# A change to a kernel

A Trainium2 kernel in raw Bass. Each change is traced through the code before it is run; then its result is given, and at the end why.

## The inputs

The reference program's inputs, by name, type and shape:

~~~text
x: float32 [64, 2048, 24, 12]
L0_conv_pe_w: float32 [2048, 768]
L0_conv_pe_b: float32 [768]
L0_conv_ln_g: float32 [768]
L0_conv_ln_b: float32 [768]
L0_conv_in_w: float32 [768, 3072]
L0_conv_conv_w: float32 [1536, 1, 3]
L0_conv_conv_b: float32 [1536]
L0_conv_A_log: float32 [1536, 16]
L0_conv_xproj_w: float32 [1536, 80]
L0_conv_dtproj_w: float32 [48, 1536]
L0_conv_dtproj_b: float32 [1536]
L0_conv_D_param: float32 [1536]
L0_conv_out_w: float32 [1536, 2048]
L1_conv_pe_w: float32 [2048, 768]
L1_conv_pe_b: float32 [768]
L1_conv_ln_g: float32 [768]
L1_conv_ln_b: float32 [768]
L1_conv_in_w: float32 [768, 3072]
L1_conv_conv_w: float32 [1536, 1, 3]
L1_conv_conv_b: float32 [1536]
L1_conv_A_log: float32 [1536, 16]
L1_conv_xproj_w: float32 [1536, 80]
L1_conv_dtproj_w: float32 [48, 1536]
L1_conv_dtproj_b: float32 [1536]
L1_conv_D_param: float32 [1536]
L1_conv_out_w: float32 [1536, 2048]
L2_conv_pe_w: float32 [2048, 768]
L2_conv_pe_b: float32 [768]
L2_conv_ln_g: float32 [768]
L2_conv_ln_b: float32 [768]
L2_conv_in_w: float32 [768, 3072]
L2_conv_conv_w: float32 [1536, 1, 3]
L2_conv_conv_b: float32 [1536]
L2_conv_A_log: float32 [1536, 16]
L2_conv_xproj_w: float32 [1536, 80]
L2_conv_dtproj_w: float32 [48, 1536]
L2_conv_dtproj_b: float32 [1536]
L2_conv_D_param: float32 [1536]
L2_conv_out_w: float32 [1536, 2048]
L3_conv_pe_W: float32 [2048, 768]
L3_conv_pe_b: float32 [768]
L3_conv_ln_g: float32 [768]
L3_conv_ln_b: float32 [768]
L3_conv_in_W: float32 [768, 3072]
L3_conv_conv_w: float32 [1536, 1, 3]
L3_conv_conv_b: float32 [1536]
L3_conv_xproj_W: float32 [1536, 80]
L3_conv_dt_W: float32 [48, 1536]
L3_conv_dt_b: float32 [1536]
L3_conv_A_log: float32 [1536, 16]
L3_conv_D_param: float32 [1536]
L3_conv_out_W: float32 [1536, 2048]
~~~

## The kernel

This version passes the check below. Parts that the changes do not touch are left out, as marked.

~~~python
from contextlib import ExitStack
import numpy as np
import concourse.bass as bass
from concourse import mybir
ALU = mybir.AluOpType
ACT = mybir.ActivationFunctionType
AX = mybir.AxisListType
F32 = mybir.dt.float32
P = 128
LAYERS = 4
B, C, H, W = 64, 2048, 24, 12
PIX = H * W
G3 = 3
T = G3 * G3
HID, INNER, STATE, RANK = 768, 1536, 16, 48
EPS = 1e-5
GN_GROUPS = 32
CJ = C // P
KH = HID // P
KI = INNER // P
DBC = RANK + 2 * STATE
HALVES = 2
HB = B // HALVES
TOK = HB * T
QB = 4
QG = B // QB
HG = HB // QB
CHUNKS = 4
JC = CJ // CHUNKS
CHUNK = JC * TOK
PACK = JC * QB * T
NQ = 4
NS = STATE // NQ
NDA, NST = 2, 4
STEPS = KI * NQ
MB = 4
NZ = 4
MT = 4
XB = QB
FREE = 1
V_PEB, V_G, V_B = 0, KH, 2 * KH
V_CW = 3 * KH
V_CB = V_CW + 3 * KI
V_DTB = V_CB + KI
V_D = V_DTB + KI
V_A = V_D + KI
NV = V_A + KI * STATE
C_ID, C_BLK, C_ONE = 0, P, 2 * P
C_RS, C_PS, C_LE, C_EN, C_IE = (3 * P + T * n for n in range(5))
NC = 3 * P + 5 * T
def interpolation(n_out):
    src = np.clip((np.arange(n_out) + 0.5) * (G3 / n_out) - 0.5, 0.0, G3 - 1.0)
    i0 = np.minimum(np.floor(src).astype(int), G3 - 1)
    i1 = np.minimum(i0 + 1, G3 - 1)
    r = np.zeros((n_out, G3))
    r[np.arange(n_out), i0] += 1 - (src - i0)
    r[np.arange(n_out), i1] += src - i0
    return r
def constants():
    u = np.array([[1.0, 1, 1], [1, 0, -1], [1, -2, 1]])
    n1 = (u * u).sum(1)
    ry, rx = interpolation(H), interpolation(W)
    gy = ((ry @ u.T) ** 2).sum(0)
    gx = ((rx @ u.T) ** 2).sum(0)
    py = np.kron(np.eye(G3), np.ones((1, H // G3))) / (H // G3)
    px = np.kron(np.eye(G3), np.ones((1, W // G3))) / (W // G3)
    ly = np.array([(py @ ry @ u[k]) @ u[k] / n1[k] for k in range(G3)])
    lx = np.array([(px @ rx @ u[k]) @ u[k] / n1[k] for k in range(G3)])
    e = np.sqrt(np.outer(gy, gx)).ravel()
    lam = np.outer(ly, lx).ravel()
    n = np.outer(n1, n1).ravel()
    con = np.zeros((P, NC), np.float32)
    con[:, C_ID:C_ID + P] = np.eye(P)
    lanes = P // GN_GROUPS
    con[:, C_BLK:C_BLK + P] = np.kron(np.eye(GN_GROUPS), np.ones((lanes, lanes)))
    con[:, C_ONE:C_ONE + P] = 1.0 / HID
    con[:, C_RS:C_RS + T] = 1 / e
    con[:, C_PS:C_PS + T] = e / (lam * n * (PIX // T))
    con[:, C_LE:C_LE + T] = lam / e
    con[:, C_EN:C_EN + T] = e / n
    con[:, C_IE:C_IE + T] = 1 / e
    rmat = np.kron(ry, rx).T
    spread = np.zeros((2 * QB * T, 2 * QB, PIX), np.float32)
    for i in range(2 * QB):
        spread[i * T:(i + 1) * T, i] = rmat
    return con, spread
BACK_STEP = [0, 1, 2, 4, 5, 6, 7, 9, 10, 11, 12, 13, 14, 15, 17, 18]
CHUNK_STEP = [BACK_STEP[c * JC + JC - 1] + 1 for c in range(CHUNKS)]
SUM_STEP = [n + 1 for n in CHUNK_STEP]
GN_STEP = SUM_STEP[-1] + 1
VEC_STEP = GN_STEP
PE_STEP = [GN_STEP + n for n in (2, 3, 4, 5, 7, 8)]
LN_STEP = PE_STEP[-1] + 1
IN_STEP = [LN_STEP + n for n in (3, 4, 5, 6, 8, 9, 10, 11, 11, 12, 12, 13)]
TANH_STEP = IN_STEP[-1] + 1
XP_STEP = TANH_STEP + 1
DT_STEP = [[XP_STEP + 1, 6, 19][m // MT] for m in range(KI)]
Z_STEP = [n for n in (3, 8, 16, GN_STEP + 1, GN_STEP + 6, LN_STEP + 7) for _ in range(2)]
assert DT_STEP[0] < STEPS - 1
GATE_STEP = 2
assert all((m - NZ + 1) * NQ + GATE_STEP < n < (m + 1) * NQ + GATE_STEP - 1 for m, n in enumerate(Z_STEP))
def on(n, steps):
    return [i for i, at in enumerate(steps) if at == n]
class Plan:
    def __init__(self, back, here, front):
        self.steps = []
        for n in range(STEPS):
            todo = []
            if back:
                todo += [("out", j) for j in on(n, BACK_STEP)]
            if here:
                todo += [("dt", m) for m in on(n, DT_STEP) if m >= MT]
            if front:
                todo += [("pe", m) for m in on(n, PE_STEP)]
                todo += [("in", i) for i in on(n, IN_STEP)]
                todo += [("xp", i) for i in range(2) if n == XP_STEP]
                todo += [("dt", m) for m in on(n, DT_STEP) if m < MT]
            if here:
                todo += [("z", m) for m in on(n, Z_STEP)]
            self.steps.append(todo)
        every = [e for todo in self.steps for e in todo]
        self.product = {e: i for i, e in enumerate(e for e in every if e[0] != "xp")}
        self.chunks = [e for e in every if e[0] in ("out", "pe", "xp") or (e[0] in ("in", "z") and e[1] % 2 == 0)]
        self.chunk = {e: i for i, e in enumerate(self.chunks)}
        assert len(self.chunks) % 2 == 0
FIRST, SLOT_0, MIDDLE, SLOT_LAST, ENDING = (Plan(*which) for which in (
    (False, False, True), (False, True, True), (True, True, True), (True, True, False), (True, False, False)))
ROUND = 2 * len(MIDDLE.product), 2 * len(MIDDLE.chunks)
assert ROUND[0] % MB == 0
class Order:
    def __init__(self, eng, sem):
        self.eng, self.sem, self.base, self.k = eng, sem, 0, 0
    def done(self, ins):
        ins.then_inc(self.sem, 1)
        self.k += 1
    def wait(self):
        self.eng.wait_ge(self.sem, self.base + self.k)
    def link(self, ins):
        self.done(ins)
        self.wait()
    def loop(self, start, end, per):
        return _OrderLoop(self, start, end, per)
class _OrderLoop:
    def __init__(self, order, start, end, per):
        self.o, self.start, self.end, self.per = order, start, end, per
    def __enter__(self):
        o = self.o
        self.base, self.k = o.base, o.k
        self.fori = o.eng.Fori(self.start, self.end)
        i = self.fori.__enter__()
        o.base, o.k = self.base + self.k + (i - self.start) * self.per, 0
        return i
    def __exit__(self, *e):
        o = self.o
        if e[0] is None:
            assert o.k == self.per, (o.k, self.per)
        self.fori.__exit__(*e)
        o.base, o.k = self.base, self.k + (self.end - self.start) * self.per
def functionals(dve, o, S, M, ct, out, tmp, freed=None):
    a0, a1, a2, d0, d1, d2, m01, m23, a01, aw, dw, mdiff, msum = tmp
    for g, (a, d) in enumerate(((a0, d0), (a1, d1), (a2, d2))):
        o.done(dve.tensor_tensor(a, S[g], S[5 - g], ALU.add))
        o.done(dve.tensor_tensor(d, S[g], S[5 - g], ALU.subtract))
    o.done(dve.tensor_tensor(m01, M[0], M[1], ALU.add))
    o.done(dve.tensor_tensor(m23, M[2], M[3], ALU.add))
    o.wait()
    ins = dve.tensor_tensor(a01, a0, a1, ALU.add)
    if freed:
        ins.then_inc(freed[0], 1)
    else:
        o.done(ins)
    o.done(dve.scalar_tensor_tensor(aw, a1, 0.25, a0, ALU.mult, ALU.add))
    o.done(dve.tensor_tensor(out[3], d0, d1, ALU.add))
    o.done(dve.scalar_tensor_tensor(dw, d1, 0.75, d0, ALU.mult, ALU.add))
    o.done(dve.tensor_tensor(mdiff, m23, m01, ALU.subtract))
    o.done(dve.tensor_tensor(msum, m23, m01, ALU.add))
    o.wait()
    if freed:
        dve.wait_ge(*freed)
    o.done(dve.tensor_tensor(out[0], a01, a2, ALU.add))
    o.done(dve.scalar_tensor_tensor(out[4], a2, -2.0, a01, ALU.mult, ALU.add))
    o.done(dve.scalar_tensor_tensor(a0, a2, -1.25, aw, ALU.mult, ALU.add))
    o.done(dve.scalar_tensor_tensor(d0, d2, 0.25, dw, ALU.mult, ALU.add))
    o.wait()
    o.done(dve.scalar_tensor_tensor(out[2], mdiff, 3 * ct, a0, ALU.mult, ALU.add))
    o.done(dve.scalar_tensor_tensor(out[1], msum, -ct, d0, ALU.mult, ALU.add))
    o.wait()
FUNCTIONALS = 20
def to_points(dve, o, src, dst):
    o.done(dve.tensor_tensor(dst(0), src(0), src(2), ALU.add))
    o.done(dve.scalar_tensor_tensor(dst(1), src(2), -2.0, src(0), ALU.mult, ALU.add))
    o.wait()
    o.link(dve.tensor_tensor(dst(2), dst(0), src(1), ALU.subtract))
    o.link(dve.tensor_tensor(dst(0), dst(0), src(1), ALU.add))
def to_modes(dve, o, src, dst):
    o.done(dve.tensor_tensor(dst(0), src(0), src(2), ALU.add))
    o.done(dve.tensor_tensor(dst(1), src(0), src(2), ALU.subtract))
    o.wait()
    o.link(dve.scalar_tensor_tensor(dst(2), src(1), -2.0, dst(0), ALU.mult, ALU.add))
    o.link(dve.tensor_tensor(dst(0), dst(0), src(1), ALU.add))
def along_x(buf, n):
    v = buf[:, 0:n * T].rearrange("p (r k) -> p r k", k=G3)
    return lambda k: v[:, :, k]
def along_y(buf, n):
    v = buf[:, 0:n * T].rearrange("p (r y x) -> p r y x", y=G3, x=G3)
    return lambda k: v[:, :, k, :]
# ... lines 207 to 245 left out
        def _(sp):
            sp.dma_start(con[:], con_d).then_inc(con_full, 16)
            def load(image, i):
                sp.dma_start(xb[:, i, :], xv[bass.ds(image, 1)].rearrange("o p n -> (o p) n")).then_inc(x_full[i], 16)
            for i in range(XB):
                load(i, i)
            with sp.Fori(0, QG - 1) as g:
                for i in range(XB):
                    read = 2 * FREE + g * QB + i + 1
                    sp.wait_ge(x_moments, read)
                    sp.wait_ge(ysum_full, read)
                    load((g + 1) * QB + i, i)
# ... lines 258 to 275 left out
        def _(pe):
            pe.wait_ge(con_full, 16)
            with pe.Fori(0, QG) as g:
                for i in range(QB):
                    pe.wait_ge(x_full[i], (g + 1) * 16)
                    pe.wait_ge(ysum_full, 2 * FREE + g * QB + i - 1)
                    v = xb[:, i, :].rearrange("p (c jg k w) -> p c jg k w", c=CHUNKS, k=4, w=W)
                    for c in range(CHUNKS):
                        for k in range(4):
                            ins = pe.matmul(sums[:, i % 2, c, 0:JC * 6 * W], con[:, C_ID:C_ID + P], v[:, c, :, k, :],
                                            start=(k == 0), stop=(k == 3))
                    ins.then_inc(x_summed, 1)
# ... lines 288 to 305 left out
            def square(g):
                act.wait_ge(staged, g + 1)
                act.activation(sq_r[:], stage[:, 0].rearrange("p j b k -> p (j b k)"), ACT.Square).then_inc(r_squared, 1)
# ... lines 309 to 321 left out
            def image(g, i):
                dve.wait_ge(x_full[i], (g + 1) * 16)
                vm = xb[:, i, :].rearrange("p (j g k w) -> p j g k w", g=6, k=4, w=W)[:, :, 1:5]
                bb = [row_b[:, n, :].rearrange("p (j g w) -> p j g w", g=4, w=W) for n in range(2)]
                o.done(dve.tensor_tensor(bb[0], vm[:, :, :, 3, :], vm[:, :, :, 0, :], ALU.subtract))
                dve.tensor_tensor(bb[1], vm[:, :, :, 2, :], vm[:, :, :, 1, :], ALU.subtract).then_inc(x_moments, 1)
                o.wait()
                dve.wait_ge(x_moments, 2 * FREE + g * QB + i + 1)
                o.done(dve.scalar_tensor_tensor(ymom[:, i, :], row_b[:, 0, :], 3.0, row_b[:, 1, :], ALU.mult, ALU.add))
                o.wait()
            def temps(buf, moments, n):
                v = [buf[:, i, :] for i in range(9)] + [row_b[:, 0, 0:n]] + [moments[:, i * n:(i + 1) * n] for i in range(3)]
                return v[0:8] + v[10:13] + v[8:10]
# ... lines 335 to 358 left out
                def spread(v, n):
                    return v.unsqueeze(1).unsqueeze(1).broadcast_to([P, QB, CJ, n])
# ... lines 361 to 384 left out
def layers(nc, sb, ps, sem, con_d, vec_d, pe_d, in_d, xp_d, dt_d, out_d, pr_d, s_d, bc_d, cperp):
# ... lines 386 to 395 left out
    hid = sb("hid", [P, 2, KH * TOK], F32)
    zs = sb("zs", [P, NZ, TOK], F32)
    dbc = sb("dbc", [DBC, TOK], F32)
    softp = sb("softp", [P, MT * TOK], F32)
    bc = sb("bc", [P, 2 * STATE, TOK], F32)
    dA = sb("dA", [P, NDA, NS * TOK], F32)
# ... lines 402 to 409 left out
    tok2 = ld[:, 2 * CHUNK:2 * CHUNK + KH * TOK]
    mm_ps = ps("mm_ps", [P, MB, 512], F32)
    y_ps = ps("y_ps", [P, 2, 512], F32)
    gm_ps = ps("gm_ps", [P, 512], F32)[:, 0:HB]
# ... lines 414 to 422 left out
    bc_stored = sem("bc_stored")
    bc_full = [sem(f"bc_full{q}") for q in range(NQ)]
    mm_done = sem("mm_done")
    mm_free = [sem(f"mm_free{i}") for i in range(MB)]
    p_sum, r_sum, r_sq = sem("p_sum"), sem("r_sum"), sem("r_sq")
    ge_done = sem("ge_done")
# ... lines 429 to 434 left out
    xs_mid, conv_tanh, u_ready = sem("xs_mid"), sem("conv_tanh"), sem("u_ready")
    z_tanh = sem("z_tanh")
    xp_done, dbc_ready = sem("xp_done"), sem("dbc_ready")
    dtw_full = sem("dtw_full")
# ... lines 439 to 450 left out
    LAST = LAYERS * HALVES - 1
    GROUPS = KI // MT
    def chunk4(buf):
        return buf.rearrange("p (g j n) -> p g j n", j=JC, n=QB * T)
    class Slot:
        def __init__(self, plan, s, l, h, before, rounds, back, here, front):
            self.plan, self.s, self.l, self.h = plan, s, l, h
            self.products, self.chunks = before[0], before[1] // 2 + rounds * ROUND[1] // 2
            self.rounds, self.uses = rounds * ROUND[0], rounds * (ROUND[0] // MB)
            self.back, self.here, self.front = back, here, front
        def made(self, *e):
            return self.rounds + self.products + self.plan.product[e] + 1
        def bank(self, *e):
            n = self.products + self.plan.product[e]
            return n % MB, self.uses + n // MB
        def used(self, *e):
            n = self.products + self.plan.product[e]
            return [self.uses + (n + MB - k) // MB for k in range(MB)]
        def weights(self, *e):
            n = self.plan.chunk[e]
            return n % 2, self.chunks + n // 2 + 1
    def each_slot(run, loop):
        def after(*plans):
            return sum(len(p.product) for p in plans), sum(len(p.chunks) for p in plans)
        start = (FIRST, SLOT_0)
        run(Slot(FIRST, -1, None, 1, (0, 0), 0, None, None, 0))
        run(Slot(SLOT_0, 0, 0, 0, after(FIRST), 0, None, 0, 0))
        with loop(0, LAYERS - 1) as l:
            run(Slot(MIDDLE, l * 2 + 1, l, 1, after(*start), l, l, l, l + 1))
            run(Slot(MIDDLE, l * 2 + 2, l + 1, 0, after(*start, MIDDLE), l, l, l + 1, l + 1))
        run(Slot(SLOT_LAST, LAST, LAYERS - 1, 1, after(*start), LAYERS - 1, LAYERS - 1, LAYERS - 1, None))
        run(Slot(ENDING, LAST + 1, None, 0, after(*start, SLOT_LAST), LAYERS - 1, LAYERS - 1, None, None))
    def row(w, l, chunk):
        w = w[l] if isinstance(l, int) else w[bass.ds(l, 1)].rearrange("a c p n -> (a c) p n")
        return w[chunk]
    with nc.Block() as block:
        @block.sync
        def _(sp):
            def finished(t, e):
                kind, i = e
                if kind == "xp":
                    return xp_done, 2 * (t.s + 1) + i + 1
                return mm_done, t.made(kind, i + (kind in ("in", "z")))
            def run(t):
                plan = t.plan
                for n, e in enumerate(plan.chunks):
                    kind, i = e
                    if e == ("xp", 0):
# ... lines 499 to 513 left out
        def _(pool):
            pool.dma_start(con[:], con_d).then_inc(con_full, 16)
            def move(dst, src):
                pool.sem_inc(pool_steps, 1)
                return pool.dma_start(dst, src)
            def load_s(h, c):
                move(lds[:, c % 2, :], s_d[h, c]).then_inc(s_full[c % 2], 16)
            def load_pr(h, c):
                for a, buf in ((1, ldp[c % 2]), (0, ldr[c % 2])):
                    move(buf.rearrange("p (g n) -> p g n", n=PACK),
                         pr_d[h * HG:(h + 1) * HG, :, a, c * PACK:(c + 1) * PACK].rearrange("g p n -> p g n")
                         ).then_inc(pr_full[c % 2], 16)
            def state(t, s, h):
# ... lines 527 to 539 left out
                for c in range(CHUNKS):
                    if t.back is not None:
                        for k, uses in enumerate(t.used("out", c * JC + JC - 1)):
                            pool.wait_ge(mm_free[k], FREE + uses)
                        move(s_d[h, c], lds[:, c % 2, :]).then_inc(s_stored[c % 2], 16)
                        pool.wait_ge(s_stored[c % 2], ((s - 2) * 2 + c // 2 + 1) * 16)
# ... lines 546 to 552 left out
            def spread(s, h):
                pool.wait_ge(dbc_ready, s + 1)
                move(bc_d[h], dbc[RANK:DBC, :]).then_inc(bc_stored, 16)
                pool.wait_ge(bc_stored, (s + 1) * 16)
                for q in range(NQ):
                    if not isinstance(s, int) or s > 0:
                        pool.wait_ge(sc_ready, s * STEPS - NQ + q + 1)
                    for a in range(2):
                        r = slice(a * STATE + q * NS, a * STATE + (q + 1) * NS)
                        move(bc[:, r, :], bc_d[h, r, :].unsqueeze(0).broadcast_to([P, NS, TOK])).then_inc(bc_full[q], 16)
            def run(t):
                state(t, t.s + 1, 1 - t.h)
                if t.front is not None:
                    spread(t.s + 1, 1 - t.h)
            each_slot(run, pool.Fori)
        @block.tensor
        def _(pe):
# ... lines 570 to 575 left out
            def product(t, e, ksteps, lhs, rhs):
                k, uses = t.bank(*e)
                pe.wait_ge(mm_free[k], FREE + uses)
                for n in range(ksteps):
                    ins = pe.matmul(mm_ps[:, k, 0:TOK], lhs(n), rhs(n), start=(n == 0), stop=(n == ksteps - 1))
                ins.then_inc(mm_done, 1)
            def weights(t, *e):
                k, uses = t.weights(*e)
                pe.wait_ge(w_full[k], uses * 16)
                return wring[:, k, :]
# ... lines 586 to 620 left out
            def norm_sums(s, h, n):
                for c in on(n, SUM_STEP):
                    pe.wait_ge(p_sum, s * CHUNKS + c + 1)
                    pv = xy[:, h, c * CHUNK:(c + 1) * CHUNK].rearrange("p (g j b k) -> p g j b k", j=JC, b=QB, k=T)
# ... lines 625 to 632 left out
                    ins.then_inc(ge_done, 1)
                for when, src, there in ((LN_STEP + 1, tok, tok_biased), (LN_STEP + 2, tok2, tok_sq)):
                    if n == when:
                        pe.wait_ge(there, s + 1)
# ... lines 637 to 640 left out
            def state_sum(s, n):
                m, q = n // NQ, n % NQ
                if q == 0:
                    pe.wait_ge(y_free[m % 2], FREE + s * (KI // 2) + m // 2)
                pe.wait_ge(sc_ready, s * STEPS + n + 1)
                for t in range(NS // 2):
                    ins = pe.matmul(y_ps[:, m % 2, 0:TOK], ident, st[:, n % NST, t * TOK:(t + 1) * TOK],
                                    start=(q == 0 and t == 0), stop=(q == NQ - 1 and t == NS // 2 - 1))
                ins.then_inc(sc_used[n % NST], 1)
            def run(t):
                for n in range(STEPS):
                    if t.front is not None:
                        norm_sums(t.s + 1, 1 - t.h, n)
                    for e in t.plan.steps[n]:
                        project(t, e)
                    if t.here is not None and n > 0:
                        state_sum(t.s, n - 1)
                if t.here is not None:
                    state_sum(t.s, STEPS - 1)
            each_slot(run, pe.Fori)
        @block.scalar
        def _(act):
            o = Order(act, own_a)
            def step_sizes(t, s, h, g):
                if g == 0:
                    act.wait_ge(u_ready, s + 1)
                for m in range(g * MT, (g + 1) * MT):
                    k = t.bank("dt", m)[0]
                    act.wait_ge(mm_done, t.made("dt", m))
                    act.activation(xy[:, h, m * TOK:(m + 1) * TOK], mm_ps[:, k, 0:TOK], ACT.Identity,
                                   bias=vec[:, h, V_DTB + m:V_DTB + m + 1]).then_inc(mm_free[k], 1)
                for k, uses in enumerate(t.used("dt", (g + 1) * MT - 1)):
                    act.wait_ge(mm_free[k], FREE + uses)
                act.wait_ge(delta_ready, FREE + s * GROUPS + g)
                o.link(act.activation(softp[:], xy[:, h, g * MT * TOK:(g + 1) * MT * TOK], ACT.Abs))
                o.link(act.activation(softp[:], softp[:], ACT.Exp, scale=-1.0))
                act.activation(softp[:], softp[:], ACT.Ln, bias=1.0).then_inc(sp_ready, 1)
            def front_step(t, s, h, n):
                if n == VEC_STEP:
                    act.wait_ge(vec_full, (s + 1) * 16)
                    o.done(act.activation(half_cw[:], vec[:, h, V_CW:V_CW + 4 * KI], ACT.Copy, scale=0.5))
                    o.link(act.activation(neg_a[:, h, :], vec[:, h, V_A:V_A + KI * STATE], ACT.Exp))
                    o.link(act.activation(neg_a[:, h, :], neg_a[:, h, :], ACT.Copy, scale=-1.0))
                for c in on(n, CHUNK_STEP):
                    act.wait_ge(r_sum, s * CHUNKS + c + 1)
                    act.activation(ldr[c % 2], ldr[c % 2], ACT.Square).then_inc(r_sq, 1)
                if n == GN_STEP:
                    act.wait_ge(gn_var, s + 1)
                    act.activation(small[:, 3, :], small[:, 3, :], ACT.Sqrt).then_inc(gn_std, 1)
                if n == LN_STEP:
                    act.wait_ge(tok_points, s + 1)
                    for m in range(KH):
                        v = tok[:, m * TOK:(m + 1) * TOK]
                        ins = act.activation(v, v, ACT.Identity, bias=vec[:, h, V_PEB + m:V_PEB + m + 1])
                    ins.then_inc(tok_biased, 1)
                if n == LN_STEP + 1:
                    act.wait_ge(tok_centred, s + 1)
                    act.activation(tok2, tok, ACT.Square).then_inc(tok_sq, 1)
                if n == LN_STEP + 2:
                    act.wait_ge(ln_sum, 2 * s + 2)
                    act.activation(rexp[:], ln_ps[:, 0:TOK], ACT.Sqrt, bias=EPS).then_inc(ln_std, 1)
                    act.wait_ge(tok_normed, s + 1)
                    for m in range(KH):
                        v = slice(m * TOK, (m + 1) * TOK)
                        ins = act.activation(hid[:, h, v], tok[:, v], ACT.Identity, scale=vec[:, h, V_G + m:V_G + m + 1],
                                             bias=vec[:, h, V_B + m:V_B + m + 1])
                    ins.then_inc(h_ready, 1)
                for i in on(n, IN_STEP):
                    act.wait_ge(mm_done, t.made("in", i))
                    act.activation(us[:, h, i * TOK:(i + 1) * TOK], mm_ps[:, t.bank("in", i)[0], 0:TOK], ACT.Identity,
                                   scale=half_cw[:, i * 3 + 1:i * 3 + 2],
                                   bias=half_cw[:, i + 3 * KI:i + 3 * KI + 1]).then_inc(xs_mid, 1)
                if n == TANH_STEP:
                    for k, uses in enumerate(t.used("in", KI - 1)):
                        act.wait_ge(mm_free[k], FREE + uses)
                    act.activation(xy[:, h, 0:KI * TOK], us[:, h, :], ACT.Tanh).then_inc(conv_tanh, 1)
                if n == XP_STEP:
                    act.wait_ge(xp_done, 2 * s + 2)
                    act.activation(dbc[:], xp_ps[0:DBC, 0:TOK], ACT.Copy).then_inc(dbc_ready, 1)
                if n == DT_STEP[0]:
                    step_sizes(t, s, h, 0)
            def factors(s, h, n, func, bias):
                m, q = n // NQ, n % NQ
                if n == 0:
                    act.wait_ge(dA_zero, 1)
                if n % (MT * NQ) == 0:
                    act.wait_ge(delta_ready, FREE + s * GROUPS + n // (MT * NQ) + 1)
                act.wait_ge(dA_free[n % NDA], FREE + s * (STEPS // NDA) + n // NDA)
                d = xy[:, h, m * TOK:(m + 1) * TOK].rearrange("p (b t) -> p b t", t=T)[:, :, 1:T]
                for t in range(NS):
                    v = dA[:, n % NDA, t * TOK:(t + 1) * TOK].rearrange("p (b t) -> p b t", t=T)[:, :, 1:T]
                    a = m * STATE + q * NS + t
                    ins = act.activation(v, d, func, bias=bias, scale=neg_a[:, h, a:a + 1])
                ins.then_inc(dA_ready, 1)
            def ahead(s, l, h, n):
                if isinstance(l, int):
                    factors(s, h, n, *((ACT.Exp, 0.0) if l < LAYERS - 1 else (ACT.Identity, 1.0)))
                elif h == 1:
                    factors(s, h, n, ACT.Exp, 0.0)
                else:
                    with act.If(l < LAYERS - 1):
                        factors(s, h, n, ACT.Exp, 0.0)
                    with act.Else():
                        factors(s, h, n, ACT.Identity, 1.0)
            def run(t):
                here = t.here is not None
                if here:
                    ahead(t.s, t.l, t.h, 0)
                for n in range(STEPS):
                    if here and n + 1 < STEPS:
                        ahead(t.s, t.l, t.h, n + 1)
                    if here:
                        for g in range(1, GROUPS):
                            if n == DT_STEP[g * MT]:
                                step_sizes(t, t.s, t.h, g)
                    if t.front is not None:
                        front_step(t, t.s + 1, 1 - t.h, n)
                    if here:
                        for m in on(n, Z_STEP):
                            act.wait_ge(mm_done, t.made("z", m))
                            if m >= NZ:
                                act.wait_ge(sc_ready, t.s * STEPS + (m - NZ + 1) * NQ + GATE_STEP + 2)
                            act.activation(zs[:, m % NZ, :], mm_ps[:, t.bank("z", m)[0], 0:TOK], ACT.Tanh,
                                           scale=0.5).then_inc(z_tanh, 1)
            each_slot(run, lambda a, b: o.loop(a, b, HALVES * (3 + 2 * GROUPS)))
        @block.vector
        def _(dve):
            o = Order(dve, own_d)
            for k in range(MB):
                dve.sem_inc(mm_free[k], FREE)
            for k in range(2):
                dve.sem_inc(y_free[k], FREE)
            dve.sem_inc(yhat_ready, FREE)
            dve.sem_inc(delta_ready, FREE)
            for q in range(NDA):
                dve.sem_inc(dA_free[q], FREE)
            dve.memset(dA[:], 0.0).then_inc(dA_zero, 1)
            dve.wait_ge(con_full, 16)
            le = con[:, C_LE:C_LE + T].unsqueeze(1).broadcast_to([P, HB, T])
            en = con[:, C_EN:C_EN + T].unsqueeze(1).broadcast_to([P, MT * HB, T])
            dve.wait_ge(cgrp_sum, 1)
            o.link(dve.tensor_scalar(cgrp[:], ln_ps[:, 0:B], 1.0, None, ALU.mult))
            def images(v):
                return v.rearrange("p (b t) -> p b t", t=T)
            def read_out(t, *e):
                for k, uses in enumerate(t.used(*e)):
                    dve.wait_ge(mm_free[k], FREE + uses)
            def back_step(t, s, h, n):
                for j in on(n - 1, BACK_STEP):
                    c, k = j // JC, t.bank("out", j)[0]
                    if j % JC == 0:
                        dve.wait_ge(s_full[c % 2], ((s + 2) * (CHUNKS // 2) + c // 2 + 1) * 16)
                    dve.wait_ge(mm_done, t.made("out", j))
                    v = chunk4(lds[:, c % 2, :])[:, :, j % JC, :]
                    dve.tensor_tensor(v, v, mm_ps[:, k, 0:TOK].rearrange("p (g n) -> p g n", g=HG), ALU.add
                                      ).then_inc(mm_free[k], 1)
            def step_sizes(s, h, g):
                dve.wait_ge(sp_ready, s * GROUPS + g + 1)
                v = xy[:, h, g * MT * TOK:(g + 1) * MT * TOK]
                dve.scalar_tensor_tensor(v, v, 0.0, softp[:], ALU.max, ALU.add).then_inc(delta_ready, 1)
            def front_step(t, s, h, n):
                mean, esum, mm2, var, rstd = (small[:, i, :] for i in range(5))
                for c in on(n, CHUNK_STEP):
                    k = c % 2
                    dve.wait_ge(pr_full[k], (s * (CHUNKS // 2) + c // 2 + 1) * 32)
                    dve.wait_ge(s_full[k], (s * (CHUNKS // 2) + c // 2 + 1) * 16)
                    if t.back is not None:
                        read_out(t, "out", c * JC + JC - 1)
                    dve.tensor_tensor(xy[:, h, c * CHUNK:(c + 1) * CHUNK], ldp[k], lds[:, k, :], ALU.add).then_inc(p_sum, 1)
                    dve.tensor_tensor(ldr[k], ldr[k], lds[:, k, :], ALU.add).then_inc(r_sum, 1)
                if n == GN_STEP:
                    dve.wait_ge(ge_done, (s + 1) * CHUNKS)
                    o.done(dve.tensor_scalar(mean, gm_ps, 1.0 / (C // GN_GROUPS), None, ALU.mult))
                    o.done(dve.tensor_reduce(esum, ge_ps.rearrange("p (b k) -> p b k", k=T), AX.X, ALU.add))
                    o.wait()
                    o.done(dve.tensor_tensor(esum, esum, cgrp[:, h * HB:(h + 1) * HB], ALU.add))
                    o.done(dve.tensor_tensor(mm2, mean, mean, ALU.mult))
                    o.wait()
                    o.link(dve.scalar_tensor_tensor(var, mm2, -float(C // GN_GROUPS), esum, ALU.mult, ALU.add))
                    dve.tensor_scalar(var, var, 1.0 / (C // GN_GROUPS * PIX), EPS, ALU.mult, ALU.add).then_inc(gn_var, 1)
                    for c in range(CHUNKS):
                        v = xy[:, h, c * CHUNK:(c + 1) * CHUNK].rearrange("p (g j b k) -> p g j b k", j=JC, b=QB, k=T)[:, :, :, :, 0]
                        mb = mean.rearrange("p (g b) -> p g b", b=QB).unsqueeze(2).broadcast_to([P, HG, JC, QB])
                        o.done(dve.tensor_tensor(v, v, mb, ALU.subtract))
                if n == GN_STEP + 1:
                    dve.wait_ge(gn_std, s + 1)
                    o.link(dve.reciprocal(rstd, var))
                    o.link(dve.tensor_scalar(images(rexp[:]), rstd.unsqueeze(2).broadcast_to([P, HB, T]), 1.0, None, ALU.mult))
                    for c in range(CHUNKS):
                        v = chunk4(xy[:, h, c * CHUNK:(c + 1) * CHUNK])
                        rb = rexp[:].rearrange("p (g n) -> p g n", g=HG).unsqueeze(2).broadcast_to([P, HG, JC, QB * T])
                        ins = dve.tensor_tensor(v, v, rb, ALU.mult)
                    ins.then_inc(pn_ready, 1)
                for m in on(n - 1, PE_STEP):
                    k = t.bank("pe", m)[0]
                    dve.wait_ge(mm_done, t.made("pe", m))
                    dve.tensor_tensor(images(tok[:, m * TOK:(m + 1) * TOK]), images(mm_ps[:, k, 0:TOK]), le,
                                      ALU.mult).then_inc(mm_free[k], 1)
                tk = tok.rearrange("p (m n) -> p m n", n=TOK)
                def over_m(v):
                    return v.unsqueeze(1).broadcast_to([P, KH, TOK])
                if n == LN_STEP:
                    read_out(t, "pe", KH - 1)
                    to_points(dve, o, along_x(tok, KH * HB), along_x(tok2, KH * HB))
                    yi, yo = along_y(tok2, KH * HB), along_y(tok, KH * HB)
                    o.done(dve.tensor_tensor(yo(0), yi(0), yi(2), ALU.add))
                    o.done(dve.scalar_tensor_tensor(yo(1), yi(2), -2.0, yi(0), ALU.mult, ALU.add))
                    o.wait()
                    o.link(dve.tensor_tensor(yo(2), yo(0), yi(1), ALU.subtract))
                    dve.tensor_tensor(yo(0), yo(0), yi(1), ALU.add).then_inc(tok_points, 1)
                if n == LN_STEP + 1:
                    dve.wait_ge(ln_sum, 2 * s + 1)
                    o.link(dve.tensor_scalar(rexp[:], ln_ps[:, 0:TOK], 1.0, None, ALU.mult))
                    dve.tensor_tensor(tk, tk, over_m(rexp[:]), ALU.subtract).then_inc(tok_centred, 1)
                if n == LN_STEP + 2:
                    dve.wait_ge(ln_std, s + 1)
                    o.link(dve.reciprocal(rexp[:], rexp[:]))
                    dve.wait_ge(tok_centred, s + 1)
                    dve.tensor_tensor(tk, tk, over_m(rexp[:]), ALU.mult).then_inc(tok_normed, 1)
                for i in on(n - 1, IN_STEP):
                    k = t.bank("in", i)[0]
                    dve.wait_ge(xs_mid, s * KI + i + 1)
                    uv, pv = images(us[:, h, i * TOK:(i + 1) * TOK]), images(mm_ps[:, k, 0:TOK])
                    o.link(dve.scalar_tensor_tensor(uv[:, :, 1:T], pv[:, :, 0:T - 1], half_cw[:, i * 3:i * 3 + 1],
                                                    uv[:, :, 1:T], ALU.mult, ALU.add))
                    dve.scalar_tensor_tensor(uv[:, :, 0:T - 1], pv[:, :, 1:T], half_cw[:, i * 3 + 2:i * 3 + 3],
                                             uv[:, :, 0:T - 1], ALU.mult, ALU.add).then_inc(mm_free[k], 1)
                if n == TANH_STEP:
                    dve.wait_ge(conv_tanh, s + 1)
                    read_out(t, "in", KI - 1)
                    dve.scalar_tensor_tensor(us[:, h, :], xy[:, h, 0:KI * TOK], 1.0, us[:, h, :], ALU.add, ALU.mult
                                             ).then_inc(u_ready, 1)
                if n == STEPS - 1:
                    step_sizes(s, h, 0)
            def drive(s, h, n):
                m, q = n // NQ, n % NQ
                tile = slice(m * TOK, (m + 1) * TOK)
                u, delta = us[:, h, :], xy[:, h, :]
                if n == 0:
                    dve.wait_ge(u_ready, s + 1)
                if n % (MT * NQ) == 0:
                    dve.wait_ge(delta_ready, FREE + s * GROUPS + n // (MT * NQ) + 1)
                if m == 0:
                    dve.wait_ge(bc_full[q], (s + 1) * 32)
                if q == 0:
                    o.link(dve.tensor_tensor(wt[:], delta[:, tile], u[:, tile], ALU.mult))
                v = st[:, n % NST, :].rearrange("p (n t) -> p n t", t=TOK)
                dve.wait_ge(sc_used[n % NST], FREE + s * (STEPS // NST) + n // NST)
                dve.tensor_tensor(v, bc[:, q * NS:(q + 1) * NS, :],
                                  wt[:].unsqueeze(1).broadcast_to([P, NS, TOK]), ALU.mult).then_inc(driven, 1)
            def recurrence(s, h, n):
                q = n % NQ
                if n == 0:
                    drive(s, h, 0)
                buf = st[:, n % NST, :]
                v = buf.rearrange("p (n t) -> p n t", t=TOK)
                dve.wait_ge(driven, s * STEPS + n + 1)
                dve.wait_ge(dA_ready, s * STEPS + n + 1)
                dve.tensor_tensor_scan(buf, dA[:, n % NDA, :], buf, 0.0, ALU.mult, ALU.add).then_inc(dA_free[n % NDA], 1)
                if n + 1 < STEPS:
                    drive(s, h, n + 1)
                dve.wait_ge(dA_free[n % NDA], FREE + s * (STEPS // NDA) + n // NDA + 1)
                o.done(dve.tensor_tensor(v, v, bc[:, STATE + q * NS:STATE + (q + 1) * NS, :], ALU.mult))
            def halve(n):
                v = st[:, n % NST, :].rearrange("p (n t) -> p n t", t=TOK)
                o.wait()
                dve.tensor_tensor(v[:, 0:NS // 2], v[:, 0:NS // 2], v[:, NS // 2:NS], ALU.add).then_inc(sc_ready, 1)
            def gated(t, s, h, m):
                tile = slice(m * TOK, (m + 1) * TOK)
                u = us[:, h, :]
                last = m * NQ + NQ - 1
                dve.wait_ge(sc_used[last % NST], FREE + s * (STEPS // NST) + last // NST + 1)
                dve.scalar_tensor_tensor(u[:, tile], u[:, tile], vec[:, h, V_D + m:V_D + m + 1], y_ps[:, m % 2, 0:TOK],
                                         ALU.mult, ALU.add).then_inc(y_free[m % 2], 1)
                dve.wait_ge(y_free[m % 2], FREE + s * (KI // 2) + m // 2 + 1)
                k, uses = t.bank("z", m)
                dve.wait_ge(mm_free[k], FREE + uses + 1)
                o.link(dve.scalar_tensor_tensor(u[:, tile], u[:, tile], 0.5, zs[:, m % NZ, :], ALU.mult, ALU.mult))
                if m % MT == MT - 1:
                    some = slice((m + 1 - MT) * TOK, (m + 1) * TOK)
                    uv, tmp = u[:, some], xy[:, h, some]
                    to_modes(dve, o, along_x(uv, MT * HB), along_x(tmp, MT * HB))
                    to_modes(dve, o, along_y(tmp, MT * HB), along_y(uv, MT * HB))
                    if m == KI - 1:
                        dve.tensor_tensor(images(uv), images(uv), en, ALU.mult).then_inc(yhat_ready, 1)
                    else:
                        o.done(dve.tensor_tensor(images(uv), images(uv), en, ALU.mult))
            def run(t):
                s, h = t.s, t.h
                for n in range(STEPS):
                    if t.here is not None:
                        recurrence(s, h, n)
                        halve(n)
                        if n % NQ == GATE_STEP and n > NQ:
                            gated(t, s, h, n // NQ - 1)
                    if t.back is not None:
                        back_step(t, s - 1, 1 - h, n)
                    if t.front is not None:
                        front_step(t, s + 1, 1 - h, n)
                    if t.here is not None:
                        for g in range(1, GROUPS):
                            if n == DT_STEP[g * MT] + 1:
                                step_sizes(s, h, g)
                        for m in on(n - 1, Z_STEP):
                            dve.wait_ge(z_tanh, s * KI + m + 1)
                            k = t.bank("z", m)[0]
                            dve.scalar_tensor_tensor(zs[:, m % NZ, :], zs[:, m % NZ, :], 1.0, mm_ps[:, k, 0:TOK],
                                                     ALU.add, ALU.mult).then_inc(mm_free[k], 1)
                if t.here is not None:
                    gated(t, s, h, KI - 1)
            per = 5 + 4 + 2 + 7 + 2 + KI + KI + STEPS + KI + 9 * (KI // MT) - 1
            each_slot(run, lambda a, b: o.loop(a, b, HALVES * per))
def apply(nc, sb, ps, sem, x, con_d, spread_d, s_d, out):
    PB = 2 * QB
    RT = PB * T
    AB = 2 * QB
    con = sb("ap_con", [P, NC], F32)
    spread = sb("ap_spread", [RT, PB, PIX], F32)
    xa = sb("xa", [P, AB, CJ, PIX], F32)
    modes = sb("modes", [P, 2, CJ * RT], F32)
    points = sb("points", [P, CJ * RT], F32)
    turned = sb("turned", [RT, C], F32)
    acc = ps("acc", [P, 2, 4, 512], F32)
    con_full = sem("ap_con_full")
    s_full = [sem(f"ap_s_full{i}") for i in range(2)]
    x_full = [sem(f"xa_full{i}") for i in range(AB)]
    x_stored = [sem(f"xa_stored{i}") for i in range(AB)]
    points_ready = sem("points_ready")
    turned_ps = sem("turned_ps")
    acc_read = sem("acc_read")
    resized = sem("resized")
    own = sem("ap_dve_own")
    xv = x.rearrange("b (p j) h w -> b p (j h w)", p=P)
    ov = out.rearrange("b (p j) h w -> b p (j h w)", p=P)
    GROUPS = B // PB
    QUADS = PB * CHUNKS + 2
    def image(v, b):
        return v[bass.ds(b, 1)].rearrange("o p n -> (o p) n")
    with nc.Block() as block:
        @block.sync
        def _(sp):
            for k in range(2):
                sp.wait_ge(s_full[k], 32)
            for i in range(AB):
                sp.dma_start(xa[:, i].rearrange("p j n -> p (j n)"), image(xv, i)).then_inc(x_full[i], 16)
            with sp.Fori(0, B // AB - 1) as n:
                for i in range(AB):
                    sp.wait_ge(x_stored[i], (n + 1) * 16)
                    sp.dma_start(xa[:, i].rearrange("p j n -> p (j n)"), image(xv, (n + 1) * AB + i)).then_inc(x_full[i], 16)
        @block.gpsimd
        def _(pool):
            pool.dma_start(con[:], con_d).then_inc(con_full, 16)
            pool.dma_start(spread[:].rearrange("p b n -> p (b n)"), spread_d).then_inc(con_full, 16)
            def fetch(h, g, k):
                for gg in range(2):
                    src = s_d[h:h + 1].rearrange("o c p (g n) -> (o p) c g n", g=HG)[:, :, g * 2 + gg, :]
                    pool.dma_start(modes[:, k, :].rearrange("p (c g n) -> p c g n", c=CHUNKS, g=2)[:, :, gg, :],
                                   src).then_inc(s_full[k], 16)
            for g in range(GROUPS):
                if g >= 2:
                    pool.wait_ge(points_ready, g - 1)
                fetch(g // (GROUPS // HALVES), g % (GROUPS // HALVES), g % 2)
        @block.scalar
        def _(act):
            def store(b, i, uses):
                act.wait_ge(acc_read, uses)
                act.dma_start(image(ov, b), xa[:, i].rearrange("p j n -> p (j n)")).then_inc(x_stored[i], 16)
            with act.Fori(0, GROUPS) as g:
                for i in range(PB):
                    store(g * PB + i, i % AB, 2 * FREE + g * QUADS + 2 + (i + 1) * CHUNKS)
            for i in range(AB):
                act.wait_ge(x_stored[i], B // AB * 16)
        @block.tensor
        def _(pe):
            pe.sem_inc(resized, FREE)
            pe.wait_ge(con_full, 32)
            with pe.Fori(0, GROUPS) as g:
                pe.wait_ge(points_ready, g + 1)
                pv = points[:].rearrange("p (j n) -> p j n", j=CJ)
                for e in range(2):
                    pe.wait_ge(acc_read, 2 * FREE + g * QUADS + e - 1)
                    for j in range(CJ // 2):
                        jj = e * (CJ // 2) + j
                        dst = acc[0:RT, e].rearrange("p a n -> p (a n)")[:, j * P:(j + 1) * P]
                        ins = pe.matmul(dst, pv[:, jj, :], con[:, C_ID:C_ID + P], start=True, stop=True)
                    ins.then_inc(turned_ps, 1)
                pe.wait_ge(acc_read, 2 * FREE + g * QUADS + 2)
                for i in range(PB):
                    for c in range(CHUNKS):
                        pe.wait_ge(acc_read, 2 * FREE + g * QUADS + 2 + i * CHUNKS + c - 1)
                        for j in range(JC):
                            ins = pe.matmul(acc[:, c % 2, j, 0:PIX], turned[:, (c * JC + j) * P:(c * JC + j + 1) * P],
                                            spread[:, i, :], start=True, stop=True)
                        ins.then_inc(resized, 1)
        @block.vector
        def _(dve):
            o = Order(dve, own)
            dve.sem_inc(acc_read, 2 * FREE)
            dve.wait_ge(con_full, 32)
            ie = con[:, C_IE:C_IE + T].unsqueeze(1).broadcast_to([P, CJ * PB, T])
            def points_of(k, uses):
                dve.wait_ge(s_full[k], uses * 32)
                m = modes[:, k, :]
                v = m.rearrange("p (r t) -> p r t", t=T)
                o.link(dve.tensor_tensor(v, v, ie, ALU.mult))
                to_points(dve, o, along_x(m, CJ * PB), along_x(points, CJ * PB))
                to_points(dve, o, along_y(points, CJ * PB), along_y(m, CJ * PB))
                pv = points[:].rearrange("p (c j g n) -> p c g j n", c=CHUNKS, j=JC, g=2)
                mv = m.rearrange("p (c g j n) -> p c g j n", c=CHUNKS, g=2, j=JC)
                for c in range(CHUNKS):
                    ins = dve.tensor_copy(pv[:, c], mv[:, c])
                ins.then_inc(points_ready, 1)
# ... lines 1053 to 1073 left out
def program(nc, t, out):
    ctx = ExitStack()
    with ctx:
        cperp = ctx.enter_context(nc.sbuf_tensor("cperp", [P, B], F32))
        pr_d = nc.dram_tensor("pr_scratch", (QG, P, 2, CJ * QB * T), F32, kind="Internal").ap()
        s_d = nc.dram_tensor("s_scratch", (HALVES, CHUNKS, P, CHUNK), F32, kind="Internal").ap()
        bc_d = nc.dram_tensor("bc_scratch", (HALVES, 2 * STATE, TOK), F32, kind="Internal").ap()
        def phase(build, *args):
            with ExitStack() as own:
                build(nc, lambda n, shape, dt: own.enter_context(nc.sbuf_tensor(n, shape, dt)),
                      lambda n, shape, dt: own.enter_context(nc.psum_tensor(n, shape, dt)),
                      lambda n: ctx.enter_context(nc.semaphore(n)), *args)
# ... lines 1086 to 1088 left out
def kernel(**inputs):
    import concourse.bacc as _bacc
    from concourse.bass_utils import run_bass_kernel_spmd as _run
    def layer(l):
        new = {"pe_W": "pe_w", "in_W": "in_w", "xproj_W": "xproj_w", "dt_W": "dtproj_w", "dt_b": "dtproj_b", "out_W": "out_w"}
        pre = f"L{l}_conv_"
        return {new.get(n[len(pre):], n[len(pre):]): np.asarray(v) for n, v in inputs.items() if n.startswith(pre)}
    ls = [layer(l) for l in range(LAYERS)]
    def cols(v, n):
        return v.reshape(n, P, -1).transpose(1, 0, 2).reshape(P, -1)
# ... lines 1099 to 1113 left out
    t = {n: nc.dram_tensor(f"{n}_dram", a.shape, mybir.dt.from_np(a.dtype), kind="ExternalInput").ap() for n, a in arrays.items()}
    out = nc.dram_tensor("out_dram", (B, C, H, W), F32, kind="ExternalOutput").ap()
# ... lines 1116 to 1119 left out
~~~

## The check

Each version is built for the chip and then run in the instruction-level simulator with its race detector on. The run must end, and the outputs must be finite and agree with the reference within bounds. A version can fail by a data race, a semaphore race, a deadlock, NaN or inf, wrong values, a read of memory that it has not written, or a refusal by the build. The simulator fills memory that was never written with NaN and refuses most reads of bytes that still belong to an earlier tile.

## Change 1, to the kernel above

~~~diff
--- before.py
+++ after.py
@@ -89,16 +89,16 @@
 SUM_STEP = [n + 1 for n in CHUNK_STEP]
 GN_STEP = SUM_STEP[-1] + 1
 VEC_STEP = GN_STEP
-PE_STEP = [GN_STEP + n for n in (2, 3, 4, 5, 7, 8)]
+PE_STEP = [GN_STEP + n for n in (2, 3, 5, 6, 8, 9)]
 LN_STEP = PE_STEP[-1] + 1
-IN_STEP = [LN_STEP + n for n in (3, 4, 5, 6, 8, 9, 10, 11, 11, 12, 12, 13)]
+IN_STEP = [LN_STEP + n for n in (3, 4, 5, 5, 6, 8, 9, 10, 10, 11, 11, 12)]
 TANH_STEP = IN_STEP[-1] + 1
 XP_STEP = TANH_STEP + 1
 DT_STEP = [[XP_STEP + 1, 6, 19][m // MT] for m in range(KI)]
-Z_STEP = [n for n in (3, 8, 16, GN_STEP + 1, GN_STEP + 6, LN_STEP + 7) for _ in range(2)]
+Z_STEP = [n for n in (3, 8, 16, GN_STEP + 1, GN_STEP + 7, LN_STEP + 7) for _ in range(2)]
 assert DT_STEP[0] < STEPS - 1
 GATE_STEP = 2
-assert all((m - NZ + 1) * NQ + GATE_STEP < n < (m + 1) * NQ + GATE_STEP - 1 for m, n in enumerate(Z_STEP))
+assert all((m - NZ + 1) * NQ + GATE_STEP < n < (m + 1) * NQ + GATE_STEP - 2 for m, n in enumerate(Z_STEP))
 def on(n, steps):
     return [i for i, at in enumerate(steps) if at == n]
 class Plan:
@@ -751,12 +751,12 @@
                         ahead(t.s, t.l, t.h, n + 1)
                     if here:
                         for g in range(1, GROUPS):
-                            if n == DT_STEP[g * MT]:
+                            if n == DT_STEP[g * MT] + 1:
                                 step_sizes(t, t.s, t.h, g)
                     if t.front is not None:
                         front_step(t, t.s + 1, 1 - t.h, n)
                     if here:
-                        for m in on(n, Z_STEP):
+                        for m in on(n - 1, Z_STEP):
                             act.wait_ge(mm_done, t.made("z", m))
                             if m >= NZ:
                                 act.wait_ge(sc_ready, t.s * STEPS + (m - NZ + 1) * NQ + GATE_STEP + 2)
@@ -933,19 +933,19 @@
                         halve(n)
                         if n % NQ == GATE_STEP and n > NQ:
                             gated(t, s, h, n // NQ - 1)
+                        for m in on(n - 2, Z_STEP):
+                            dve.wait_ge(z_tanh, s * KI + m + 1)
+                            k = t.bank("z", m)[0]
+                            dve.scalar_tensor_tensor(zs[:, m % NZ, :], zs[:, m % NZ, :], 1.0, mm_ps[:, k, 0:TOK],
+                                                     ALU.add, ALU.mult).then_inc(mm_free[k], 1)
                     if t.back is not None:
                         back_step(t, s - 1, 1 - h, n)
                     if t.front is not None:
                         front_step(t, s + 1, 1 - h, n)
                     if t.here is not None:
                         for g in range(1, GROUPS):
-                            if n == DT_STEP[g * MT] + 1:
+                            if n == DT_STEP[g * MT] + 3:
                                 step_sizes(s, h, g)
-                        for m in on(n - 1, Z_STEP):
-                            dve.wait_ge(z_tanh, s * KI + m + 1)
-                            k = t.bank("z", m)[0]
-                            dve.scalar_tensor_tensor(zs[:, m % NZ, :], zs[:, m % NZ, :], 1.0, mm_ps[:, k, 0:TOK],
-                                                     ALU.add, ALU.mult).then_inc(mm_free[k], 1)
                 if t.here is not None:
                     gated(t, s, h, KI - 1)
             per = 5 + 4 + 2 + 7 + 2 + KI + KI + STEPS + KI + 9 * (KI // MT) - 1
~~~

### Trace

1. Hunks.
 - Constants: PE_STEP, IN_STEP and two Z_STEP pairs change, the assert tightens. This alters product order, the four `mm_ps` banks and `wring` order.
 - Scalar: `step_sizes` for g=1,2 and the z tanh run one step later (`xy`, `softp`, `zs`, `mm_free`).
 - Vector: the z multiply runs at Z+2, before `back_step`; `step_sizes` runs at DT+3 (`delta_ready`, `mm_free`).

2. Numbers. CHUNK_STEP is 5,10,14,19 and GN_STEP is 21. PE_STEP becomes 23,24,26,27,29,30, with LN_STEP 31. IN_STEP becomes 34,35,36,36,37,39,40,41,41,42,42,43. TANH, XP and DT[0] stay at 44, 45, 46. Z_STEP pairs are 3,8,16,22,28,38. Upper bounds of the assert: m=0 3<4, m=2 8<12, m=4 16<20, m=6 22<28, m=8 28<36, m=10 38<44. Lower bounds, tightest: m=5 16>10, m=7 22>18, m=9 28>26, m=11 38>34. Both asserts hold.

3. MIDDLE product order: out0-2 (0-2), z0,z1 (3,4), out3-5 (5-7), dt4-7 (8-11), out6 (12), z2,z3 (13,14), out7-13 (15-21), z4,z5 (22,23), out14,15 (24,25), dt8-11 (26-29), z6,z7 (30,31), pe0-3 (32-35), z8,z9 (36,37), pe4,5 (38,39), in0-4 (40-44), z10,z11 (45,46), in5-11 (47-53), dt0-3 (54-57). There are 58, so ROUND[0] is 116, divisible by 4.

4. Does a later z release block `read_out`? At vector step 5, chunk 0 needs products 0-5 freed. z0,z1 are freed in the moved block at step 5, before `back_step` frees out3 and before `front_step` waits. Chunk 1 at step 10 needs z2,z3, freed at step 10 in that same early block, and dt4-7, freed by scalar step 7. Chunk 3 at 19 needs z4,z5, freed at 18. LN at 31 needs z8,z9, freed at 30. TANH at 44 needs z10,z11, freed at 40.

5. Can PE and vector lock? Vector step f needs `state_sum(f-3)`, issued in PE step f-2, so a bank needed at PE step k must be freed by vector step k+1. Tight cases: dt7 (k=6) needs out5, freed at 7; out9 (k=11) needs z2, at 10; dt11 (k=19) needs out15, at 19; pe2 (k=26) needs z6, at 24; in7,in8 (k=41) need z10,z11, at 40; in11 (k=43) needs in7, at 42. The others have room. Vector releases also follow product order.

6. Can scalar stall the ring? Scalar step 7 issues `ahead` for factor 8, then waits for dt7. dt7 needs vector step 7, whose factor 7 was issued at scalar step 6. At step 20, dt11 needs vector step 19 only. Vector waits `sp_ready` at 9 and 22, after scalar 7 and 20. The deltas are first needed by `ahead` 16 at scalar step 15 and `ahead` 32 at 31. These waits make no cycle.

7. Is `zs` overwritten early? Tanh m>=4 waits for `(m - NZ + 1) * NQ + GATE_STEP + 2`; for m=9 that is 28, so halve 27, which follows gated(5) at step 26 and its `o.link`. Scalar step 29 does not need a later vector step. Multiply at Z+2 precedes gated at 4(m+1)+2: 5 before 6, 40 before 46. `gated` also waits `FREE + uses + 1`. Across slots, z3 at scalar step 9 comes after `ahead` 10, which waits for scan 8 of that slot, issued after gated(11) had waited its link.

8. `softp` and `xy`: scalar g=2 waits `delta_ready` for g=1, given at vector step 9. The next slot's g=0 at scalar 46 waits for step 22's increment. Group 1 of `xy` is written at scalar 7; the gating scratch for group 0 at step 18 is elsewhere. That closes the reuse.

9. Weight ring: in4's chunk is used at 37 and 39 with z10's chunk between; in6 takes in4's slot only after `finished` names in5. in8/in9 and in10/in11 are not split by two chunks. The sync waits are partly left out, but they derive from `plan.chunks`.

10. Counts and other plans. The moved multiply increments `mm_free`, not `own_d`, so `per` stands; scalar links are unchanged. SLOT_0: dt6 needs z0, freed at 5; dt10 needs z4, freed at 18. SLOT_LAST: z8 takes dt10's bank, freed at scalar 20. FIRST has no z. Each bank has one product at a time, so act and vector increments on one `mm_free` stay ordered through PE.

11. PSUM neighbours: scalar reads a z bank, then vector waits `z_tanh` before reading it, and PE waits for the release. Operands keep their shapes and memories. `project` and part of `norm_sums` are left out; the LN-relative steps keep their distances (ln_sum at 32 and 33, h_ready at 33, first in at 34).

12. Weighing. No fault follows from the printed lines. The riskiest change is the z release at Z+2 against chunk waits at 5 and 10; its placement ahead of `back_step` and `front_step` closes it. The forecast is a pass.

Verdict before the run: it passes the check (chance of passing: 91 in 100).

### Result

The version passed the check.

## Why change 1 passed

A near version deadlocked:

~~~text
DeadlockException: Deadlock detected!
simulate(): machine quiescent with 42 timeline(s) still parked — deadlock:
  core 0 I-14062: parked on SemWait { wait: SyncWait { sync_type: semaphore, id: 133, ant_name: Some("mm_done"), wait_mode: sem_ge_reg, wait_value: None, wait_reg: Some("SP_tmp_1271") }, receive_overhead_ns: 0 }
  core 0 I-1911: parked on SemWait { wait: SyncWait { sync_type: semaphore, id: 134, ant_name: Some("mm_free0"), wait_mode: sem_ge_reg, wait_value: None, wait_reg: Some("Pool_tmp_1908") }, receive_overhead_ns: 8 }
[cut]
~~~

From that version to this one:

~~~diff
--- before.py
+++ after.py
@@ -934,4 +934,9 @@
                         if n % NQ == GATE_STEP and n > NQ:
                             gated(t, s, h, n // NQ - 1)
+                        for m in on(n - 2, Z_STEP):
+                            dve.wait_ge(z_tanh, s * KI + m + 1)
+                            k = t.bank("z", m)[0]
+                            dve.scalar_tensor_tensor(zs[:, m % NZ, :], zs[:, m % NZ, :], 1.0, mm_ps[:, k, 0:TOK],
+                                                     ALU.add, ALU.mult).then_inc(mm_free[k], 1)
                     if t.back is not None:
                         back_step(t, s - 1, 1 - h, n)
@@ -942,9 +947,4 @@
                             if n == DT_STEP[g * MT] + 3:
                                 step_sizes(s, h, g)
-                        for m in on(n - 2, Z_STEP):
-                            dve.wait_ge(z_tanh, s * KI + m + 1)
-                            k = t.bank("z", m)[0]
-                            dve.scalar_tensor_tensor(zs[:, m % NZ, :], zs[:, m % NZ, :], 1.0, mm_ps[:, k, 0:TOK],
-                                                     ALU.add, ALU.mult).then_inc(mm_free[k], 1)
                 if t.here is not None:
                     gated(t, s, h, KI - 1)
~~~

In a MIDDLE slot the most fragile place is vector step 5. `CHUNK_STEP[0]` is `BACK_STEP[3] + 1` = 5, so `front_step` calls `read_out(t, "out", 3)`. `used` turns that into a wait until products 0 to 5 are released. Two of these are z0 and z1 (products 3 and 4), made at step 3 and, under `on(n - 2, Z_STEP)`, released by the vector engine itself in step 5.

In the passing version the z block stands after `gated` and before `back_step` and `front_step`, so both increments are issued before the wait. Step 10 is alike: `read_out(t, "out", 7)` covers z2 and z3.

The near version has the block after `front_step`. The vector engine's queue is in order, so it waits at step 5 for increments that stand behind the wait. In the first MIDDLE slot 64 products come before, so z1 falls in bank 0. Pool's `used("out", c * JC + JC - 1)` wait starts with that bank, which fits the printed `mm_free0`. The `mm_done` wait on SP is likely downstream; the vector wait is not in the printed part, and register values are not shown.

The kernel before the change kept the block last but used `n - 1`, releasing z0, z1 at step 4 and z2, z3 at step 9. The deciding rule comes from the code: a wait must not precede its own engine's needed increment.

On a chip. No chip run of this version is shown, and a pass in the simulator leaves that open.

The trace in hindsight. The forecast was right. Step 4 decided it: it asked whether the later z release blocks `read_out`, found z0 and z1 among products 0 to 5 at step 5, and z2 and z3 in the wait at step 10, and closed both by the block's place before `front_step`. Step 12 named the same place as the riskiest. The recount gives the 58 products of step 3, the bank pairs of step 5 and the `zs` bound of 28 in step 7 again. Step 9 rested in part on left-out sync waits, and step 11 on left-out parts of `project` and `norm_sums`; the pass settles those doubts for the simulator only.

To carry over. When a release moves one step later in a software-pipelined in-order queue, list every wait on that same engine that counts the released product, and check that in the step where the two meet the increment is issued before the wait.
